# A change to a kernel

A Trainium2 kernel in raw Bass. Each change is traced through the code before it is run; then its result is given, and at the end why.

## The inputs

From the reference program:

~~~python
kernel_name = 'mk_decoder_postln_d1_seqx_r8_61fc00'
~~~

The reference program's inputs, by name, type and shape:

~~~text
x: float32 [4, 256, 256]
ctx_1024: float32 [4, 256, 128]
L0_attn_weight_qkv: float32 [3072, 256]
L0_attn_weight_proj: float32 [256, 2048]
L0_xattn_in_proj_w: float32 [256, 128]
L0_xattn_conv_w: float32 [256, 1, 4]
L0_xattn_conv_b: float32 [256]
L0_xattn_x_proj_w: float32 [40, 256]
L0_xattn_dt_proj_w: float32 [256, 8]
L0_xattn_dt_proj_b: float32 [256]
L0_xattn_A_log: float32 [256, 16]
L0_xattn_D: float32 [256]
L0_ffn_W_up: float32 [256, 256]
L0_ffn_W_down: float32 [256, 256]
L0_ffn_W_gate: float32 [8, 256]
L0_ffn_W_expert: float32 [256, 256]
~~~

## The kernel

This version passes the check below. Parts that the changes do not touch are left out, as marked.

~~~python
from contextlib import ExitStack
import concourse.bass as bass
from concourse import mybir
ALU = mybir.AluOpType
ACT = mybir.ActivationFunctionType
AX = mybir.AxisListType
F32 = mybir.dt.float32
F16 = mybir.dt.float16
BF16 = mybir.dt.bfloat16
I32 = mybir.dt.int32
P = 128
B, S, HID = 4, 256, 256
# ... lines 13 to 15 left out
NG = B * NKV
T = B * S
KT = HID // P
DM, NS, DC, DTR = 128, 16, 4, 8
DT = 256 // P
NE = 8
EPS = 1e-5
PE, ACTE, DVE, POOL = (mybir.EngineType.PE, mybir.EngineType.Activation, mybir.EngineType.DVE, mybir.EngineType.Pool)
LAG = 3
PE_TILE = DT * (NG - 1 - LAG) - 1
TILES = DT * NS
# ... lines 27 to 34 left out
def decoder_kernel(nc, xT, x, wqkvT, wpT, ctxT, inT, conv_w, conv_b, xprojT, dtT, dt_b, A_log, D_skip,
                   upT, downT, gateT, expert, out):
    bc_rows = nc.dram_tensor("bc_rows", (2 * NS, T), F32, kind="Internal").ap()
    with ExitStack() as ctx:
        def sb(name, shape, dt=F32):
            return ctx.enter_context(nc.sbuf_tensor(name, shape, dt))
        def sem(name):
            return ctx.enter_context(nc.semaphore(name))
        xT_f = sb("xT_f", [P, KT, T])
# ... lines 44 to 51 left out
        resid = sb("resid", [P, B * KT, HID])
# ... lines 53 to 74 left out
        a_mat = sb("a_mat", [P, DT, NS])
        d_col = sb("d_col", [P, DT])
        u = sb("u", [P, DT, T])
        dt = sb("dt", [P, DT, T])
        du = sb("du", [P, DT, T])
        y_acc = sb("y_acc", [P, DT, T])
# ... lines 81 to 91 stand in the diff
        rstd = sb("rstd", [P, 2 * B])
        veps = sb("veps", [P, 2 * B])
# ... lines 94 to 99 left out
        top_r = sb("top_r", [P, 2 * B, 1])
        rw = sb("rw", [P, 2 * B, 2])
# ... lines 102 to 107 stand in the diff
        x2T = wq_flat[:, 4096:6144].rearrange("p (k t) -> p k t", k=KT)
        wp_flat = wp_f[:].rearrange("p h n -> p (h n)")
        hidden = wp_flat[:, 0:2048].rearrange("p (k t) -> p k t", k=KT)
        res3 = wp_flat[:, 2048:4096].rearrange("p (t n) -> p t n", n=HID)
        res2 = y_acc[:].rearrange("p j (t n) -> p (j t) n", n=HID)
        y_ps = ctx.enter_context(nc.psum_tensor("y_ps", [P, 4, 512], F32))
        bank = [y_ps[:, n, :] for n in range(4)]
        bank += [ctx.enter_context(nc.psum_tensor(f"bank{n}", [P, 512], F32))[:] for n in range(4, 8)]
        ps_s0 = bank[0][:].rearrange("p (h t) -> p h t", h=QPG)
        ps_s1 = [bank[1 + n][:].rearrange("p (h t) -> p h t", h=2) for n in range(2)]
        ps_proj, ps_o = bank[4], bank[7]
        ps_pt = [bank[5], bank[6]]
        x_loaded, x_rest_loaded = sem("x_loaded"), sem("x_rest_loaded")
# ... lines 121 to 126 stand in the diff
        wq_hi_done, wq_lo_done = sem("wq_hi_done"), sem("wq_lo_done")
        wp_hi_done, wp_lo_done = sem("wp_hi_done"), sem("wp_lo_done")
        in_done, pad_done, conv0_done, conv1_done, u_done = (sem("in_done"), sem("pad_done"), sem("conv0_done"),
                                                             sem("conv1_done"), sem("u_done"))
        xp_done, xdbl_done, dtp_done, dt_out = sem("xp_done"), sem("xdbl_done"), sem("dtp_done"), sem("dt_out")
        sp_exp, sp_ln, series0, a_exp, a_done = sem("sp_exp"), sem("sp_ln"), sem("series0"), sem("a_exp"), sem("a_done")
        series1, dt_log, dt_ready, du_done = sem("series1"), sem("dt_log"), sem("dt_ready"), sem("du_done")
        qk_ready, v_ready, qk_hi, qkv_out = sem("qk_ready"), sem("v_ready"), sem("qk_hi"), sem("qkv_out")
        scores_ready, max_done, exp_done = sem("scores_ready"), sem("max_done"), sem("exp_done")
        rsum_ready, probs_ready = sem("rsum_ready"), sem("probs_ready")
# ... lines 137 to 157 stand in the diff
            wq_v = wqkvT.rearrange("(k p) n -> p k n", p=P)
            wp_v = wpT.rearrange("(h p) n -> p h n", p=P)
            sp.dma_start(ctx_sb, ctxT).then_inc(ctx_loaded, 16)
            sp.dma_start(in_w[:], inT).then_inc(ctx_loaded, 16)
            sp.dma_start(xT_f[:, :, 0:S], xT_v[:, :, 0:S]).then_inc(x_loaded, 16)
            sp.dma_start(wqkv_f[:, :, 0:GW], wq_v[:, :, 0:GW]).then_inc(wq0_loaded, 16)
            sp.dma_start(cw[:], conv_w.rearrange("(j p) k -> p j k", p=P)).then_inc(cw_loaded, 16)
            sp.dma_start(wqkv_f[:, :, GW:2 * GW], wq_v[:, :, GW:2 * GW]).then_inc(wq1_loaded, 16)
            sp.dma_start(wp_f[:, 0:QPG, :], wp_v[:, 0:QPG, :]).then_inc(wp0_loaded, 16)
            with nc.allow_non_contiguous_dma(reason="three short columns"):
                sp.dma_start(cb[:], conv_b.rearrange("(j p) -> p j", p=P)).then_inc(scanw_loaded, 16)
                sp.dma_start(dtb[:], dt_b.rearrange("(j p) -> p j", p=P)).then_inc(scanw_loaded, 16)
                sp.dma_start(d_col[:], D_skip.rearrange("(j p) -> p j", p=P)).then_inc(scanw_loaded, 16)
            sp.dma_start(xp_w[:], xprojT.rearrange("(j p) n -> p j n", p=P)).then_inc(scanw_loaded, 16)
            sp.dma_start(dt_w[:], dtT).then_inc(scanw_loaded, 16)
            sp.dma_start(a_mat[:], A_log.rearrange("(j p) n -> p j n", p=P)).then_inc(scanw_loaded, 16)
            sp.dma_start(wqkv_f[:, :, 2 * GW:], wq_v[:, :, 2 * GW:]).then_inc(wq_loaded, 16)
# ... lines 175 to 201 stand in the diff
                sp.dma_start(out_v[b], res3[:, 2 * b:2 * b + 2, :]).then_inc(out_stored, 16)
            sp.wait_ge(out_stored, 16 * B)
        @block.tensor
        def _(pe):
# ... lines 206 to 217 left out
            def q_unit(i, pair):
                b, g = batch_group(i)
                for n in range(2):
                    m = products(ps_qkv(i, pair)[:, n * S:(n + 1) * S], wq(g, (2 * pair + n) * D), xt(b * S, S))
                m.then_inc(qk_ready, 1)
# ... lines 223 to 246 left out
            def transposes(i, h):
                k = 4 * i + h
                pe.wait_ge(probs_ready, k + 1)
                if not (isinstance(k, int) and k < 2):
                    pe.wait_ge(pt_out, k - 1)
                o = ps_pt[h % 2]
                pe.transpose(o[:, 0:P], e_sb[:, h, 0:P], ident[:])
                pe.transpose(o[:, P:2 * P], e_sb[:, h, P:2 * P], ident[:])
                pe.transpose(o[:, 2 * P:3 * P], e_sb[:, h, 2 * P:3 * P], ident[:]).then_inc(pt_ready, 1)
# ... lines 256 to 295 left out
            q_unit(0, 1)
            k_unit(0)
            v_unit(0)
            pe.wait_ge(qkv_out, 3)
            pe.wait_ge(consts_b, 2)
# ... lines 301 to 308 stand in the diff
                pv(i, 0)
# ... lines 310 to 326 stand in the diff
                if not last:
                    pe.wait_ge(qkv_out, 4 * i + 7)
                    pe.wait_ge(exp_done, 4 * i + 4)
                    scores(i + 1)
                    at("v")
# ... lines 332 to 335 left out
            def in_step0(place):
# ... lines 337 to 346 left out
                elif place == "end":
                    pe.wait_ge(xdbl_done, 2)
            def in_step1(place):
                if place == "q01":
# ... lines 351 to 357 stand in the diff
                elif place == "end":
                    pe.wait_ge(dt_out, 2)
                    pe.wait_ge(wq_lo_done, NKV)
# ... lines 361 to 374 stand in the diff
            step(0, at=in_step0)
            step(1, at=in_step1)
            step(2, at=in_step2)
            with loop(PE, 3, NG - 1) as i:
                step(i)
            def add_tile(m):
                j = m % DT
                if m < PE_TILE + DT:
                    pe.wait_ge(exp_done, 4 * NG)
# ... lines 384 to 392 stand in the diff
                for c in range(2):
# ... lines 394 to 400 stand in the diff
                for a in range(2):
                    for j in range(2):
                        m = pe.transpose(bank[4 + b][:, a * HID + j * P:a * HID + (j + 1) * P],
                                         gated[:, 2 * b + j, a * P:(a + 1) * P], ident[:])
                m.then_inc(gT_ready, 1)
            def x2_transposes(b):
# ... lines 407 to 413 stand in the diff
                pe.wait_ge(x2T_ready, b + 1)
                for o in range(2):
                    for k in range(KT):
# ... lines 417 to 449 stand in the diff
                act.wait_ge(in_done, 2 * j + c + 1)
                act.activation(x_pad[:, j, 2 * c:2 * c + 2, DC - 1:],
                               bank[4 + 2 * j + c][:].rearrange("p (b l) -> p b l", b=2), ACT.Copy).then_inc(pad_done, 1)
            def wq_high(g):
                w = slice(g * GW, (g + 1) * GW)
                act.activation(wqkv_hi[:, :, w], wqkv_f[:, :, w], ACT.Copy, scale=W_SCALE).then_inc(wq_hi_done, 1)
            act.wait_ge(x_loaded, 16)
            act.activation(xT_hi[:, :, 0:S], xT_f[:, :, 0:S], ACT.Copy).then_inc(x_hi_done, 1)
# ... lines 458 to 465 left out
            def qk_high(i, unit):
                act.wait_ge(qk_ready, 3 * i + unit + 1)
                o, n = ((q_hi[:, 0:512], 512), (q_hi[:, 512:1024], 512), (k_hi[:], 256))[unit]
                act.activation(o, ps_qkv(i, unit)[:, 0:n], ACT.Copy, scale=QK_OUT).then_inc(qk_hi, 1)
# ... lines 470 to 483 left out
            def o_high(i, pair):
                act.wait_ge(pv_done, 4 * i + 2 * pair + 2)
                if not (isinstance(i, int) and i == 0):
                    act.wait_ge(proj_done, 2 * i + pair - 1)
                act.activation(o_hi[:, 2 * pair:2 * pair + 2, :].rearrange("p h s -> p (h s)"), ps_o[:],
                               ACT.Copy).then_inc(o_hi_done, 1)
            def scan_decay(n, j):
                act.wait_ge(scan_done, 2 * n + j + 1)
                act.activation(decay[:, j, :].rearrange("p (b l) -> p b l", b=B)[:, :, 1:],
                               dt[:, j, :].rearrange("p (b l) -> p b l", b=B)[:, :, 1:], ACT.Exp,
                               scale=a_mat[:, j, bass.ds(n, 1)]).then_inc(decay_ready, 1)
            for unit in range(3):
                qk_high(0, unit)
# ... lines 497 to 500 left out
            def step(i, slot, last=False):
                pt_copy(i, 0)
                pt_copy(i, 1)
                if not last:
# ... lines 505 to 514 stand in the diff
                slot("o")
                o_high(i, 1)
                if not last:
                    for h in range(QPG):
                        exps(i + 1, h)
                slot("end")
            def in_step0(slot):
                if slot == "k":
                    act.wait_ge(x_rest_loaded, 16)
                    act.activation(xT_hi[:, :, S:], xT_f[:, :, S:], ACT.Copy).then_inc(x_hi_done, 1)
                    act.wait_ge(scanw_loaded, 16 * 6)
                    act.activation(a_mat[:], a_mat[:], ACT.Exp).then_inc(a_exp, 1)
                if slot == "o":
                    act.wait_ge(conv0_done, DC)
                    act.activation(u[:, 0, :], decay[:, 0, :], ACT.Silu, bias=cb[:, 0:1]).then_inc(u_done, 1)
                    act.wait_ge(conv1_done, 2 * DC - 1)
                    act.activation(u[:, 1, :], decay[:, 1, :], ACT.Silu, bias=cb[:, 1:2]).then_inc(u_done, 1)
# ... lines 532 to 536 left out
            def dt_copy(j, c):
                act.wait_ge(dtp_done, 2 * j + c + 1)
                w = slice(c * 512, (c + 1) * 512)
                act.activation(decay[:, j, w], bank[5 + c][:], ACT.Abs, bias=dtb[:, j:j + 1])
                act.activation(du[:, j, w], bank[5 + c][:], ACT.Relu, bias=dtb[:, j:j + 1]).then_inc(dt_out, 1)
            def soft_exp(j):
                act.wait_ge(dt_out, 2 * j + 2)
                act.activation(decay[:, j, :], decay[:, j, :], ACT.Exp, scale=-1.0).then_inc(sp_exp, 1)
            def soft_log(j):
# ... lines 546 to 571 stand in the diff
            step(1, in_step1)
            step(2, in_step2)
            step(LAG, in_step3)
            with loop(ACTE, LAG + 1, NG - 1) as i:
                step(i, scan_slots(i - LAG))
# ... lines 577 to 591 left out
            for b in range(B):
                act.wait_ge(x1_ready, 2 * b + 2)
                act.activation(z_silu[:, 2 * b:2 * b + 2, :], resid[:, 2 * b:2 * b + 2, :], ACT.Silu).then_inc(z_ready, 1)
# ... lines 595 to 601 stand in the diff
                act.activation(hidden[:, :, b * S:(b + 1) * S], bank[4 + b].rearrange("p (k s) -> p k s", k=KT),
                               ACT.Relu).then_inc(relu_done, 1)
            def route_exps(b):
                act.wait_ge(route, 7 * b + 3)
                act.activation(top_e[:, 2 * b:2 * b + 2, :], top_d[:, 2 * b:2 * b + 2, :], ACT.Exp).then_inc(route_exp, 1)
            def last_norm(b):
                act.wait_ge(shift_done, B + b + 1)
# ... lines 609 to 626 stand in the diff
            dve.tensor_tensor(xT_lo[:, :, 0:S], xT_f[:, :, 0:S], xT_hi[:, :, 0:S], ALU.subtract).then_inc(x_lo_done, 1)
            def wq_low(g):
                dve.wait_ge(wq_hi_done, g + 1)
                w = slice(g * GW, (g + 1) * GW)
                dve.scalar_tensor_tensor(out=wqkv_lo[:, :, w], in0=wqkv_f[:, :, w], scalar=W_SCALE, in1=wqkv_hi[:, :, w],
                                         op0=ALU.mult, op1=ALU.subtract).then_inc(wq_lo_done, 1)
            def wp_low(g):
                dve.wait_ge(wp_hi_done, g + 1)
                w = slice(g * QPG, (g + 1) * QPG)
                dve.scalar_tensor_tensor(out=wp_lo[:, w, :], in0=wp_f[:, w, :], scalar=W_SCALE, in1=wp_hi[:, w, :],
                                         op0=ALU.mult, op1=ALU.subtract).then_inc(wp_lo_done, 1)
# ... lines 638 to 663 left out
            def normalise_probs(i, h):
                dve.wait_ge(exp_done, 4 * i + h + 1)
                dve.reciprocal(rsum[:, h, :], esum[:, h, :]).then_inc(rsum_ready, 1)
                dve.wait_ge(rsum_ready, 4 * i + h + 1)
                dve.tensor_scalar(e_sb[:, h, 0:P], e_sb[:, h, 0:P], rsum[:, h, 0:1], None, ALU.mult)
                dve.tensor_scalar(e_sb[:, h, P:], e_sb[:, h, P:], rsum[:, h, 1:2], None, ALU.mult).then_inc(probs_ready, 1)
            def add_projection(i):
# ... lines 671 to 674 left out
                dve.scalar_tensor_tensor(out=r, in0=ps_proj[:], scalar=Y_OUT, in1=r, op0=ALU.mult,
                                         op1=ALU.add).then_inc(proj_added, 1)
# ... lines 677 to 681 left out
            def scan(n, j):
                m = 2 * n + j
                dve.wait_ge(decay_ready, m + 1)
                dve.wait_ge(drive_ready, m + 1)
                if isinstance(m, int) and m >= PE_TILE + DT:
                    dve.wait_ge(ysum_done, m - DT - PE_TILE + 1)
                else:
                    dve.wait_ge(acc_done, m + 1)
                dve.tensor_tensor_scan(h_st[:, j, 0:T], decay[:, j, :], drive[:, j, :], 0.0, ALU.mult,
                                       ALU.add).then_inc(scan_done, 1)
            def times_c(n, j):
                dve.wait_ge(scan_done, 2 * n + j + 3)
                dve.wait_ge(c_loaded, 16 * n + 16)
                dve.tensor_tensor(h_st[:, j, 0:T], h_st[:, j, 0:T], c_row[:, bass.ds(n & 1, 1), :].rearrange("p a t -> p (a t)"),
                                  ALU.mult).then_inc(hc_ready, 1)
            conv_tap(0)
            wq_low(0)
# ... lines 699 to 707 left out
            def step(i, slot, last=False):
# ... lines 709 to 720 left out
                if not last:
                    qkv_low(i + 1, 2)
                slot(3)
                o_low(i, 1)
# ... lines 725 to 732 stand in the diff
                dve.tensor_scalar(r, e, 1.0 / 3.0, -0.5, ALU.mult, ALU.add).then_inc(series0, 1)
                dve.wait_ge(series0, 1)
                dve.tensor_tensor(r, r, e, ALU.mult).then_inc(series0, 1)
                dve.wait_ge(series0, 2)
                dve.scalar_tensor_tensor(out=r, in0=r, scalar=1.0, in1=e, op0=ALU.add, op1=ALU.mult).then_inc(series0, 1)
            def softplus(j):
# ... lines 739 to 743 left out
                dve.wait_ge(sp_ln, j + 1)
                dve.copy_predicated(dt[:, j, :], small.bitcast(I32), r).then_inc(dt_log, 1)
                dve.wait_ge(dt_log, 2 * j + 2)
                dve.tensor_tensor(dt[:, j, :], dt[:, j, :], du[:, j, :], ALU.add).then_inc(dt_ready, 1)
                dve.memset(decay[:, j, :].rearrange("p (b l) -> p b l", b=B)[:, :, 0:1], 0.0).then_inc(scan_done, 1)
            def in_step0(slot):
                if slot == 0:
                    wp_low(0)
                if slot == 1:
                    conv_tap(2)
                    conv_tap(3)
                if slot == 2:
                    wq_low(2)
                    dve.wait_ge(a_exp, 1)
                    dve.tensor_scalar(a_mat[:], a_mat[:], -1.0, None, ALU.mult).then_inc(a_done, 1)
                if slot == 3:
# ... lines 760 to 766 stand in the diff
                if slot == 2:
                    wp_low(3)
            def in_step2(slot):
                if slot == 0:
                    series_of_tile0()
# ... lines 772 to 780 stand in the diff
                        (scan, times_c)[s % 2](*((n - 1, 1) if s < 2 else (n, 0)))
                return slot
            step(0, in_step0)
            step(1, in_step1)
            step(2, in_step2)
# ... lines 786 to 788 left out
            def batch_moments(buf, nth, b):
                n, two = B * nth + b, slice(2 * b, 2 * b + 2)
                for t in (2 * b, 2 * b + 1):
                    dve.bn_stats(stats[:, t, :], buf[:, t, :]).then_inc(st_done, 1)
                dve.wait_ge(st_done, 2 * n + 2)
                for t in (2 * b, 2 * b + 1):
                    dve.bn_aggr(mv[:, t, :], stats[:, t, :]).then_inc(mv_done, 1)
                dve.wait_ge(mv_done, 2 * n + 2)
                dve.tensor_scalar(veps[:, two], mv[:, two, 1], EPS, None, ALU.add).then_inc(veps_done, 1)
            def mean_shift(nth, b):
                two = slice(2 * b, 2 * b + 2)
                dve.wait_ge(rstd_done, B * nth + b + 1)
                dve.scalar_tensor_tensor(out=shift[:, two], in0=mv[:, two, 0], scalar=-1.0, in1=rstd[:, two],
                                         op0=ALU.mult, op1=ALU.mult).then_inc(shift_done, 1)
            def normalise(buf, nth, b, done):
                dve.wait_ge(rstd_done, B * nth + b + 1)
                for t in (2 * b, 2 * b + 1):
                    dve.tensor_scalar(buf[:, t, :], buf[:, t, :], mv[:, t, 0:1], rstd[:, t:t + 1], ALU.subtract,
                                      ALU.mult).then_inc(done, 1)
            def in_last_step(slot):
                scan_slots(NG - 1 - LAG)(slot)
                if slot == 2:
                    batch_moments(resid, 0, 0)
                    batch_moments(resid, 0, 1)
            step(NG - 1, in_last_step, last=True)
            batch_moments(resid, 0, 2)
# ... lines 815 to 821 stand in the diff
                elif m == PE_TILE + 3:
                    add_projection(NG - 1)
                    dve.wait_ge(proj_added, NG)
# ... lines 825 to 853 stand in the diff
                dve.reciprocal(top_r[:, two, :], top_s[:, two, :]).then_inc(route, 1)
                dve.wait_ge(route, n + 5)
                dve.tensor_tensor(rw[:, two, :], top_e[:, two, :], top_r[:, two, :].broadcast_to((P, 2, 2)),
# ... lines 857 to 878 stand in the diff
            pool.memset(mask_f[:], 0.0).then_inc(consts, 1)
# ... lines 880 to 889 left out
            def wq_high(g):
                w = slice(g * GW, (g + 1) * GW)
                pool.tensor_scalar(wqkv_hi[:, :, w], wqkv_f[:, :, w], W_SCALE, 1.0, ALU.mult, ALU.mult).then_inc(wq_hi_done, 1)
            def wp_high(g):
                w = slice(g * QPG, (g + 1) * QPG)
                pool.tensor_scalar(wp_hi[:, w, :], wp_f[:, w, :], W_SCALE, 1.0, ALU.mult, ALU.mult).then_inc(wp_hi_done, 1)
# ... lines 896 to 920 left out
            for k in range(KT):
                pool.tensor_tensor(xT_lo[:, k, S:], xT_f[:, k, S:], xT_hi[:, k, S:], ALU.subtract).then_inc(x_rest_lo, 1)
            pool.wait_ge(scanw_loaded, 16 * 6)
            for j in range(DT):
                pool.wait_ge(u_done, j + 1)
                pool.tensor_scalar(y_acc[:, j, :], u[:, j, :], d_col[:, j:j + 1], 1.0, ALU.mult, ALU.mult).then_inc(acc_done, 1)
# ... lines 927 to 940 stand in the diff
            pool.wait_ge(series1, 1)
            pool.tensor_tensor(r, r, e, ALU.mult).then_inc(series1, 1)
            pool.wait_ge(series1, 2)
# ... lines 944 to 962 stand in the diff
                    if DT * (n + 1) + j == PE_TILE + 4:
                        for b in range(B - 1):
# ... lines 965 to 971 stand in the diff
           L0_xattn_x_proj_w, L0_xattn_dt_proj_w, L0_xattn_dt_proj_b, L0_xattn_A_log, L0_xattn_D, L0_ffn_W_up, L0_ffn_W_down,
# ... lines 973 to 995 left out
~~~

## The check

Each version is built for the chip and then run in the instruction-level simulator with its race detector on. The run must end, and the outputs must be finite and agree with the reference within bounds. A version can fail by a data race, a semaphore race, a deadlock, NaN or inf, wrong values, a read of memory that it has not written, or a refusal by the build. The simulator fills memory that was never written with NaN and refuses most reads of bytes that still belong to an earlier tile. The race detector takes semaphore waits and drains, with what follows from them, as order. Queue order serves between TensorE's matmuls and transposes, except in the row-tile case below; on another engine it does not order a compute instruction's write after an earlier compute instruction's read, whatever the distance. It also counts as data races, when nothing orders them, two engines on one PSUM bank and 32-partition quadrant, reads included; two matmuls from different row tiles of one tiling mode into one bank and quadrant; and two Pool instructions in which different Q7 cores both read or both write the same 16 partitions, the cores being counted from each operand's start partition. A wait on an engine's compute instruction covers its earlier compute instructions. Most reads of SBUF or PSUM bytes last written under another tensor's name are refused, padding included.

## Change 1, to the kernel above

~~~diff
--- before.py
+++ after.py
@@ -81,11 +81,9 @@
         decay = sb("decay", [P, DT, T])
         drive = sb("drive", [P, DT, T])
         h_st = sb("h_st", [P, DT, B * (S + DC - 1)])
-        b_row = sb("b_row", [P, T])
+        b_row = sb("b_row", [P, 2, T])
         c_row = sb("c_row", [P, 2, T])
         xdbl = sb("xdbl", [DTR + 2 * NS, T])
-        up_w = sb("up_w", [P, KT, HID])
-        down_w = sb("down_w", [P, KT, HID])
         exp_w = sb("exp_w", [P, KT, HID + NE])
         stats = sb("stats", [P, 2 * B, 6])
         mv = sb("mv", [P, 2 * B, 2])
@@ -102,6 +100,8 @@
         rw_sum = sb("rw_sum", [P, 2 * B, 1])
         ctx_sb = du[:, 0, :]
         x_pad = h_st[:].rearrange("p j (b l) -> p j b l", b=B)
+        up_w = xT_f[:, :, 0:HID]
+        down_w = xT_f[:, :, HID:2 * HID]
         wq_flat = wqkv_f[:].rearrange("p k n -> p (k n)")
         z_silu = wq_flat[:, 0:2048].rearrange("p (t n) -> p t n", n=HID)
         gated = wq_flat[:, 2048:4096].rearrange("p (t n) -> p t n", n=HID)
@@ -121,6 +121,7 @@
         wq0_loaded, wq1_loaded, wq_loaded = sem("wq0_loaded"), sem("wq1_loaded"), sem("wq_loaded")
         wp0_loaded, wp_loaded = sem("wp0_loaded"), sem("wp_loaded")
         ctx_loaded, cw_loaded, scanw_loaded, late_loaded = sem("ctx_loaded"), sem("cw_loaded"), sem("scanw_loaded"), sem("late_loaded")
+        ffn_loaded = sem("ffn_loaded")
         bc_stored, b_loaded, c_loaded, out_stored = sem("bc_stored"), sem("b_loaded"), sem("c_loaded"), sem("out_stored")
         pad_zeroed, consts, consts_b = sem("pad_zeroed"), sem("consts"), sem("consts_b")
         x_hi_done, x_lo_done, x_rest_lo = sem("x_hi_done"), sem("x_lo_done"), sem("x_rest_lo")
@@ -137,21 +138,22 @@
         pt_ready, pt_out = sem("pt_ready"), sem("pt_out")
         pv_done, o_hi_done, o_lo_done = sem("pv_done"), sem("o_hi_done"), sem("o_lo_done")
         proj_done, proj_added = sem("proj_done"), sem("proj_added")
-        decay_ready, drive_ready, scan_done, hc_ready, acc_done, ysum_done = (
-            sem("decay_ready"), sem("drive_ready"), sem("scan_done"), sem("hc_ready"), sem("acc_done"), sem("ysum_done"))
+        decay_ready, drive_ready, scan_done, hc_ready, hc_last, acc_done, ysum_done = (
+            sem("decay_ready"), sem("drive_ready"), sem("scan_done"), sem("hc_ready"), sem("hc_last"), sem("acc_done"), sem("ysum_done"))
         st_done, mv_done, veps_done = sem("st_done"), sem("mv_done"), sem("veps_done")
         rstd_done, shift_done = sem("rstd_done"), sem("shift_done")
         x1_ready, z_ready, gated_ready, gT_ready, res2_ready = (sem("x1_ready"), sem("z_ready"), sem("gated_ready"),
                                                                 sem("gT_ready"), sem("res2_ready"))
         x2_ready, x2T_ps, x2T_ready = sem("x2_ready"), sem("x2T_ps"), sem("x2T_ready")
         up_done, relu_done, expert_done, down_done = sem("up_done"), sem("relu_done"), sem("expert_done"), sem("down_done")
-        route, route_exp, mix_done = sem("route"), sem("route_exp"), sem("mix_done")
+        route, route_exp = sem("route"), sem("route_exp")
+        expert_mixed, shared_mixed = sem("expert_mixed"), sem("shared_mixed")
         y_ready, y_last_ready = sem("y_ready"), sem("y_last_ready")
         def ps_qkv(i, unit):
             return bank[3 + unit if isinstance(i, int) and i == 0 else 3]
         block = ctx.enter_context(nc.Block())
-        def loop(engine, start, end):
-            return nc.Fori(start, end, engines=[engine], hint_back_edge=True)
+        def loop(engine, start, end, step=1):
+            return nc.Fori(start, end, step, engines=[engine], hint_back_edge=True)
         @block.sync
         def _(sp):
             xT_v = xT.rearrange("(k p) t -> p k t", p=P)
@@ -175,27 +177,36 @@
             sp.dma_start(wp_f[:, QPG:, :], wp_v[:, QPG:, :]).then_inc(wp_loaded, 16)
             sp.dma_start(xT_f[:, :, S:], xT_v[:, :, S:]).then_inc(x_rest_loaded, 16)
             sp.dma_start(resid[:], x.rearrange("(t p) n -> p t n", p=P)).then_inc(late_loaded, 16)
-            sp.dma_start(up_w[:], upT.rearrange("(k p) n -> p k n", p=P)).then_inc(late_loaded, 16)
-            sp.dma_start(down_w[:], downT.rearrange("(k p) n -> p k n", p=P)).then_inc(late_loaded, 16)
             sp.dma_start(exp_w[:, :, HID:], gateT.rearrange("(k p) n -> p k n", p=P)).then_inc(late_loaded, 16)
             sp.dma_start(exp_w[:, :, 0:HID], expert.rearrange("(k p) n -> p k n", p=P)).then_inc(late_loaded, 16)
+            sp.wait_ge(x_rest_lo, 2)
+            sp.dma_start(up_w, upT.rearrange("(k p) n -> p k n", p=P)).then_inc(ffn_loaded, 16)
+            sp.dma_start(down_w, downT.rearrange("(k p) n -> p k n", p=P)).then_inc(ffn_loaded, 16)
             sp.wait_ge(xdbl_done, 2)
             sp.dma_start(bc_rows, xdbl[DTR:, :]).then_inc(bc_stored, 16)
             sp.wait_ge(bc_stored, 16)
-            sp.dma_start(b_row[:], bc_rows[0:1, :].broadcast_to((P, T))).then_inc(b_loaded, 16)
+            sp.dma_start(b_row[:, 0, :], bc_rows[0:1, :].broadcast_to((P, T))).then_inc(b_loaded, 16)
             sp.dma_start(c_row[:, 0, :], bc_rows[NS:NS + 1, :].broadcast_to((P, T))).then_inc(c_loaded, 16)
+            sp.wait_ge(b_loaded, 16)
+            sp.dma_start(b_row[:, 1, :], bc_rows[1:2, :].broadcast_to((P, T))).then_inc(b_loaded, 16)
             sp.wait_ge(c_loaded, 16)
             sp.dma_start(c_row[:, 1, :], bc_rows[NS + 1:NS + 2, :].broadcast_to((P, T))).then_inc(c_loaded, 16)
-            with sp.Fori(1, NS - 2, 2) as n:
+            looped = NS - 4
+            with sp.Fori(1, looped - 1, 2) as n:
                 for m in range(2):
-                    sp.wait_ge(drive_ready, 2 * n + 2 * m)
-                    sp.dma_start(b_row[:], bc_rows[bass.ds(n + m, 1), :].broadcast_to((P, T))).then_inc(b_loaded, 16)
-                    sp.wait_ge(c_loaded, 16 * n + 16 * (m + 1))
-                    sp.wait_ge(hc_ready, 2 * n + 2 * m)
+                    sp.wait_ge(drive_ready, 2 * n + (2 * m + 1))
+                    sp.dma_start(b_row[:, m, :], bc_rows[bass.ds(n + (1 + m), 1), :].broadcast_to((P, T))
+                                 ).then_inc(b_loaded, 16)
+                    sp.wait_ge(hc_ready, 2 * n + (2 * m + 1))
                     sp.dma_start(c_row[:, m, :], bc_rows[bass.ds(n + (NS + 1 + m), 1), :].broadcast_to((P, T))
                                  ).then_inc(c_loaded, 16)
-            sp.wait_ge(drive_ready, 2 * NS - 2)
-            sp.dma_start(b_row[:], bc_rows[NS - 1:NS, :].broadcast_to((P, T))).then_inc(b_loaded, 16)
+            for s in range(looped, NS):
+                sp.wait_ge(b_loaded, 16 * s)
+                sp.wait_ge(drive_ready, 2 * (s - 1))
+                sp.dma_start(b_row[:, s % 2, :], bc_rows[s:s + 1, :].broadcast_to((P, T))).then_inc(b_loaded, 16)
+                sp.wait_ge(c_loaded, 16 * s)
+                sp.wait_ge(hc_ready, 2 * (s - 1))
+                sp.dma_start(c_row[:, s % 2, :], bc_rows[NS + s:NS + s + 1, :].broadcast_to((P, T))).then_inc(c_loaded, 16)
             out_v = out.rearrange("b (a p) n -> b p a n", p=P)
             for b in range(B):
                 sp.wait_ge(y_ready if b < B - 1 else y_last_ready, 2 * b + 2 if b < B - 1 else 2)
@@ -301,8 +312,10 @@
             scores(0)
             def step(i, last=False, at=lambda place: None):
                 transposes(i, 0)
+                if isinstance(i, int) and i == 0:
+                    pe.wait_ge(qkv_out, 4)
+                transposes(i, 1)
                 pe.wait_ge(qkv_out, 4 * i + 4)
-                transposes(i, 1)
                 at("q01")
                 if not last:
                     q_unit(i + 1, 0)
@@ -310,17 +323,16 @@
                 pv(i, 1)
                 at("pv1")
                 transposes(i, 2)
+                if not last:
+                    pe.wait_ge(qkv_out, 4 * i + 5)
+                    q_unit(i + 1, 1)
                 transposes(i, 3)
-                if not last:
-                    pe.wait_ge(qkv_out, 4 * i + 5)
-                    at("q23")
-                    q_unit(i + 1, 1)
                 at("pr01")
                 project(i, 0)
-                at("k")
                 if not last:
                     pe.wait_ge(qkv_out, 4 * i + 6)
                     k_unit(i + 1)
+                at("pv2")
                 pv(i, 2)
                 pv(i, 3)
                 at("pv3")
@@ -351,7 +363,7 @@
                     pe.wait_ge(wq_lo_done, 3)
                 elif place == "pr01":
                     pe.wait_ge(wp_lo_done, 2)
-                elif place == "k":
+                elif place == "pv2":
                     pe.wait_ge(pt_out, 2 * QPG)
                     dt_proj(0, 0)
                     dt_proj(0, 1)
@@ -361,14 +373,14 @@
                     pe.wait_ge(wp_lo_done, NKV)
                     pe.wait_ge(x_rest_lo, 2)
             def in_step2(place):
-                if place == "k":
+                if place == "pv2":
                     pe.wait_ge(pt_out, 3 * QPG)
                     dt_proj(1, 0)
                     dt_proj(1, 1)
                 elif place == "end":
                     pe.wait_ge(dt_out, 4)
             def in_last_step(place):
-                if place == "k":
+                if place == "pv2":
                     add_tile(PE_TILE)
                 elif place == "pr23":
                     add_tile(PE_TILE + 1)
@@ -384,9 +396,12 @@
                     pe.wait_ge(qkv_out, 4 * NG)
                 pe.wait_ge(hc_ready, m + 1)
                 for c in range(2):
+                    if c == 1 and m == TILES - 1:
+                        pe.wait_ge(hc_last, 1)
                     a = pe.matmul(y_ps[:, 2 * j + c, :], ident[:], h_st[:, j, c * 512:(c + 1) * 512],
                                   start=m < PE_TILE + DT, stop=m >= TILES - DT)
-                a.then_inc(ysum_done, 1)
+                    if c == 1 or m == TILES - 1:
+                        a.then_inc(ysum_done, 1)
             step(NG - 1, last=True, at=in_last_step)
             pe.wait_ge(acc_done, DT + PE_TILE)
             for j in range(DT):
@@ -394,7 +409,8 @@
                     pe.matmul(y_ps[:, 2 * j + c, :], ident[:], y_acc[:, j, c * 512:(c + 1) * 512], start=False, stop=False)
             for m in range(PE_TILE + 2, TILES):
                 add_tile(m)
-            pe.wait_ge(late_loaded, 16 * 5)
+            pe.wait_ge(late_loaded, 16 * 3)
+            pe.wait_ge(ffn_loaded, 32)
             pe.wait_ge(proj_added, NG)
             for b in range(B):
                 pe.wait_ge(gated_ready, b + 1)
@@ -407,7 +423,7 @@
                 pe.wait_ge(x2_ready, 2 * b + 2)
                 for k in range(KT):
                     for a in range(2):
-                        m = pe.transpose(bank[b][:, k * S + a * P:k * S + (a + 1) * P],
+                        m = pe.transpose(bank[4 + b][:, k * S + a * P:k * S + (a + 1) * P],
                                          res2[:, 2 * b + a, k * P:(k + 1) * P], ident[:])
                 m.then_inc(x2T_ps, 1)
             def up(b):
@@ -417,33 +433,28 @@
                         m = pe.matmul(bank[4 + b][:, o * S:(o + 1) * S], up_w[:, k, o * P:(o + 1) * P],
                                       x2T[:, k, b * S:(b + 1) * S], start=k == 0, stop=k == KT - 1)
                 m.then_inc(up_done, 1)
-            def expert_and_down(b):
+            def expert_and_gate(b):
                 for t in (2 * b, 2 * b + 1):
-                    if t < 4:
-                        pe.wait_ge(x2T_ready, t + 1)
-                    else:
-                        pe.wait_ge(mix_done, 4 * ((t - 4) // 2) + t % 2 + 1)
+                    if t >= 4:
+                        pe.wait_ge(expert_mixed, t - 3)
                     for k in range(KT):
                         m = pe.matmul(bank[t % 4][:, 0:HID + NE], x2T[:, k, t * P:(t + 1) * P], exp_w[:, k, :],
                                       start=k == 0, stop=k == KT - 1)
                     m.then_inc(expert_done, 1)
+            def down(b):
                 pe.wait_ge(relu_done, b + 1)
                 for t in (2 * b, 2 * b + 1):
                     for k in range(KT):
                         m = pe.matmul(bank[4 + b][:, (t % 2) * HID:(t % 2 + 1) * HID], hidden[:, k, t * P:(t + 1) * P],
                                       down_w[:, k, :], start=k == 0, stop=k == KT - 1)
                 m.then_inc(down_done, 1)
-            x2_transposes(0)
-            x2_transposes(1)
-            up(0)
-            x2_transposes(2)
-            up(1)
-            x2_transposes(3)
-            up(2)
-            expert_and_down(0)
-            up(3)
-            for b in range(1, B):
-                expert_and_down(b)
+            for b in range(B):
+                x2_transposes(b)
+                up(b)
+                if b:
+                    down(b - 1)
+                expert_and_gate(b)
+            down(B - 1)
         @block.scalar
         def _(act):
             def pad(j, c):
@@ -505,10 +516,10 @@
                     qk_high(i + 1, 0)
                 o_high(i, 0)
                 pt_copy(i, 2)
+                slot("q23")
+                if not last:
+                    qk_high(i + 1, 1)
                 pt_copy(i, 3)
-                if not last:
-                    slot("q23")
-                    qk_high(i + 1, 1)
                 slot("k")
                 if not last:
                     qk_high(i + 1, 2)
@@ -546,26 +557,29 @@
                 act.wait_ge(sp_exp, j + 1)
                 act.activation(dt[:, j, :], decay[:, j, :], ACT.Ln, bias=1.0).then_inc(sp_ln, 1)
             def in_step1(slot):
-                if slot == "k":
+                if slot == "o":
                     dt_copy(0, 0)
                     dt_copy(0, 1)
+            def in_step2(slot):
+                if slot == "q23":
                     soft_exp(0)
-            def in_step2(slot):
                 if slot == "k":
+                    soft_log(0)
+                if slot == "o":
                     dt_copy(1, 0)
                     dt_copy(1, 1)
                     soft_exp(1)
-                if slot == "o":
-                    soft_log(0)
+            def in_step3(slot):
+                if slot == "q23":
+                    act.wait_ge(a_done, 1)
+                    act.wait_ge(dt_ready, 1)
+                    scan_decay(0, 0)
+                if slot == "k":
                     soft_log(1)
                     act.preload_act_table(ACT.Exp)
-            def in_step3(slot):
-                if slot == "k":
-                    act.wait_ge(a_done, 1)
-                    act.wait_ge(dt_ready, 1)
-                if slot == "o":
+                if slot == "end":
                     act.wait_ge(dt_ready, 2)
-                scan_slots(0)(slot)
+                    scan_decay(0, 1)
             def scan_slots(n):
                 return lambda slot: scan_decay(n, "ko".index(slot)) if slot in "ko" else None
             step(0, in_step0)
@@ -595,7 +609,7 @@
             act.preload_act_table(ACT.Exp)
             def x2T_copy(b):
                 act.wait_ge(x2T_ps, b + 1)
-                act.activation(x2T[:, :, b * S:(b + 1) * S], bank[b].rearrange("p (k s) -> p k s", k=KT),
+                act.activation(x2T[:, :, b * S:(b + 1) * S], bank[4 + b].rearrange("p (k s) -> p k s", k=KT),
                                ACT.Copy).then_inc(x2T_ready, 1)
             def relu(b):
                 act.wait_ge(up_done, b + 1)
@@ -609,18 +623,15 @@
                 for t in (2 * b, 2 * b + 1):
                     act.activation(res3[:, t, :], res3[:, t, :], ACT.Identity, bias=shift[:, t:t + 1],
                                    scale=rstd[:, t:t + 1]).then_inc(y_ready, 1)
-            x2T_copy(0)
-            x2T_copy(1)
-            relu(0)
-            x2T_copy(2)
-            relu(1)
-            x2T_copy(3)
-            relu(2)
-            route_exps(0)
-            relu(3)
-            for b in range(1, B):
-                route_exps(b)
-                last_norm(b - 1)
+            for b in range(B):
+                x2T_copy(b)
+                if b:
+                    route_exps(b - 1)
+                relu(b)
+            last_norm(0)
+            last_norm(1)
+            route_exps(B - 1)
+            last_norm(2)
         @block.vector
         def _(dve):
             dve.wait_ge(x_hi_done, 1)
@@ -725,8 +736,8 @@
                 if not last:
                     row_max(i + 1)
                     normalise_probs(i + 1, 0)
+                    normalise_probs(i + 1, 1)
                     v_copy(i + 1)
-                    normalise_probs(i + 1, 1)
             def series_of_tile0():
                 e, r = decay[:, 0, :], drive[:, 0, :]
                 dve.wait_ge(sp_exp, 1)
@@ -760,7 +771,7 @@
                     wp_low(1)
             def in_step1(slot):
                 if slot == 0:
-                    dve.wait_ge(late_loaded, 16 * 5)
+                    dve.wait_ge(late_loaded, 16 * 3)
                     wq_low(3)
                 if slot == 1:
                     wp_low(2)
@@ -772,9 +783,9 @@
                 if slot == 3:
                     softplus(0)
             def in_step3(slot):
-                if slot == 1:
+                scan_slots(0)(slot)
+                if slot == 3:
                     softplus(1)
-                scan_slots(0)(slot)
             def scan_slots(n):
                 def slot(s):
                     if s >= 2 or not (isinstance(n, int) and n == 0):
@@ -815,7 +826,8 @@
             for m in range(PE_TILE + 2, TILES):
                 n, j = divmod(m, DT)
                 scan(n, j)
-                times_c(n, j)
+                if m < TILES - 1:
+                    times_c(n, j)
                 if m == PE_TILE + 2:
                     for b in range(B - 1):
                         mean_shift(0, b)
@@ -825,29 +837,33 @@
                     batch_moments(resid, 0, B - 1)
                 elif m == PE_TILE + 4:
                     mean_shift(0, B - 1)
-            dve.wait_ge(ysum_done, TILES - PE_TILE)
+            dve.wait_ge(scan_done, TILES + 2)
+            dve.wait_ge(c_loaded, 16 * NS)
+            for c in range(2):
+                w = slice(c * 512, (c + 1) * 512)
+                dve.tensor_tensor(h_st[:, DT - 1, w], h_st[:, DT - 1, w], c_row[:, (NS - 1) % 2, w],
+                                  ALU.mult).then_inc(hc_last if c else hc_ready, 1)
             gate_in = y_ps[:].rearrange("p (j c) (b l) -> p (c b) j l", j=DT, b=2)
             for b in range(B):
                 dve.wait_ge(z_ready, b + 1)
+                dve.wait_ge(ysum_done, TILES - PE_TILE + b // 2)
                 dve.tensor_tensor(gated[:, 2 * b:2 * b + 2, :], gate_in[:, b, :, :], z_silu[:, 2 * b:2 * b + 2, :],
                                   ALU.mult).then_inc(gated_ready, 1)
             dve.wait_ge(x1_ready, 2 * B)
-            for b in range(B):
+            def second_residual(b):
+                dve.wait_ge(gT_ready, b + 1)
+                dve.tensor_tensor(res2[:, 2 * b:2 * b + 2, :], bank[4 + b].rearrange("p (a n) -> p a n", a=2),
+                                  resid[:, 2 * b:2 * b + 2, :], ALU.add).then_inc(res2_ready, 1)
+            def gates(b):
                 two = slice(2 * b, 2 * b + 2)
-                dve.wait_ge(gT_ready, b + 1)
-                dve.tensor_tensor(res2[:, two, :], bank[4 + b].rearrange("p (a n) -> p a n", a=2),
-                                  resid[:, two, :], ALU.add).then_inc(res2_ready, 1)
-                dve.wait_ge(res2_ready, b + 1)
-                batch_moments(res2, 1, b)
-                normalise(res2, 1, b, x2_ready)
-            for b in range(B):
-                n, two = 7 * b, slice(2 * b, 2 * b + 2)
                 for t in (2 * b, 2 * b + 1):
                     dve.wait_ge(expert_done, t + 1)
                     dve.max(top[:, t, :], bank[t % 4][:, HID:HID + NE]).then_inc(route, 1)
-                dve.wait_ge(route, n + 2)
+                dve.wait_ge(route, 7 * b + 2)
                 dve.tensor_tensor(top_d[:, two, :], top[:, two, 0:2], top[:, two, 0:1].broadcast_to((P, 2, 2)),
                                   ALU.subtract).then_inc(route, 1)
+            def routing_weights(b):
+                n, two = 7 * b, slice(2 * b, 2 * b + 2)
                 dve.wait_ge(route_exp, b + 1)
                 dve.tensor_tensor(top_s[:, two, :], top_e[:, two, 0:1], top_e[:, two, 1:2], ALU.add).then_inc(route, 1)
                 dve.wait_ge(route, n + 4)
@@ -857,22 +873,48 @@
                                   ALU.mult).then_inc(route, 1)
                 dve.wait_ge(route, n + 6)
                 dve.tensor_tensor(rw_sum[:, two, :], rw[:, two, 0:1], rw[:, two, 1:2], ALU.add).then_inc(route, 1)
-                dve.wait_ge(route, n + 7)
+            def mix_expert(b):
+                dve.wait_ge(route, 7 * b + 7)
                 dve.wait_ge(x2_ready, 2 * b + 2)
                 for t in (2 * b, 2 * b + 1):
                     dve.scalar_tensor_tensor(out=res3[:, t, :], in0=bank[t % 4][:, 0:HID], scalar=rw_sum[:, t, :],
-                                             in1=res2[:, t, :], op0=ALU.mult, op1=ALU.add).then_inc(mix_done, 1)
+                                             in1=res2[:, t, :], op0=ALU.mult, op1=ALU.add).then_inc(expert_mixed, 1)
+            def mix_shared(b):
                 dve.wait_ge(down_done, b + 1)
-                dve.wait_ge(mix_done, 4 * b + 2)
-                for t in (2 * b, 2 * b + 1):
-                    dve.tensor_tensor(res3[:, t, :], bank[4 + b][:, (t % 2) * HID:(t % 2 + 1) * HID], res3[:, t, :],
-                                      ALU.add).then_inc(mix_done, 1)
-                dve.wait_ge(mix_done, 4 * b + 4)
+                dve.wait_ge(expert_mixed, 2 * b + 2)
+                r = res3[:, 2 * b:2 * b + 2, :].rearrange("p a n -> p (a n)")
+                dve.tensor_tensor(r, bank[4 + b], r, ALU.add).then_inc(shared_mixed, 1)
+            def last_moments(b):
+                dve.wait_ge(shared_mixed, b + 1)
                 batch_moments(res3, 2, b)
+            second_residual(0)
+            for b in range(B):
+                dve.wait_ge(res2_ready, b + 1)
+                batch_moments(res2, 1, b)
                 if b < B - 1:
-                    mean_shift(2, b)
-                else:
-                    normalise(res3, 2, b, y_last_ready)
+                    second_residual(b + 1)
+                normalise(res2, 1, b, x2_ready)
+                if b == B - 1:
+                    last_moments(0)
+                if b:
+                    gates(b - 1)
+                    if b == B - 1:
+                        mean_shift(2, 0)
+                    routing_weights(b - 1)
+                    mix_expert(b - 1)
+                if b > 1:
+                    mix_shared(b - 2)
+            last_moments(1)
+            mix_shared(2)
+            mean_shift(2, 1)
+            last_moments(2)
+            gates(3)
+            mean_shift(2, 2)
+            routing_weights(3)
+            mix_expert(3)
+            mix_shared(3)
+            last_moments(3)
+            normalise(res3, 2, 3, y_last_ready)
         @block.gpsimd
         def _(pool):
             pool.memset(x_pad[:, :, :, 0:DC - 1], 0.0).then_inc(pad_zeroed, 1)
@@ -927,14 +969,17 @@
             def dt_u(j):
                 pool.wait_ge(dt_ready, j + 1)
                 pool.tensor_tensor(du[:, j, :], dt[:, j, :], u[:, j, :], ALU.mult).then_inc(du_done, 1)
-            def drive_in(n, j):
+            def drive_in(n, j, half):
                 pool.wait_ge(b_loaded, 16 * n + 16)
                 pool.wait_ge(scan_done, 2 * n + j + 1)
-                pool.tensor_tensor(drive[:, j, :], du[:, j, :], b_row[:], ALU.mult).then_inc(drive_ready, 1)
+                pool.tensor_tensor(drive[:, j, :], du[:, j, :], b_row[:, half, :], ALU.mult).then_inc(drive_ready, 1)
             def accumulate(n, j):
                 pool.wait_ge(hc_ready, 2 * n + j + 1)
                 pool.wait_ge(acc_done, 2 * n + j + 1)
                 pool.tensor_tensor(y_acc[:, j, :], y_acc[:, j, :], h_st[:, j, 0:T], ALU.add).then_inc(acc_done, 1)
+            dt_u(0)
+            pool.wait_ge(du_done, 1)
+            drive_in(0, 0, 0)
             e, r = decay[:, 1, :], drive[:, 1, :]
             pool.wait_ge(sp_exp, 2)
             pool.tensor_scalar(r, e, 1.0 / 3.0, -0.5, ALU.mult, ALU.add).then_inc(series1, 1)
@@ -944,19 +989,23 @@
             pool.tensor_scalar(r, r, 1.0, 1.0, ALU.mult, ALU.add).then_inc(series1, 1)
             pool.wait_ge(series1, 3)
             pool.tensor_tensor(r, r, e, ALU.mult).then_inc(series1, 1)
-            for j in range(DT):
-                dt_u(j)
-                pool.wait_ge(du_done, j + 1)
-                drive_in(0, j)
+            dt_u(1)
+            pool.wait_ge(du_done, 2)
+            drive_in(0, 1, 0)
             def inverse_std(nth, b):
                 n, two = B * nth + b, slice(2 * b, 2 * b + 2)
                 pool.wait_ge(veps_done, n + 1)
                 pool.tensor_tensor(rstd[:, two], veps[:, two], mhalf[:, two], ALU.pow).then_inc(rstd_done, 1)
             last = PE_TILE // DT
-            with loop(POOL, 0, last) as n:
+            with loop(POOL, 0, last // 2 * 2, 2) as n:
+                for m in range(2):
+                    for j in range(DT):
+                        accumulate(n + m, j)
+                        drive_in(n + m + 1, j, (m + 1) % 2)
+            for n in range(last // 2 * 2, last):
                 for j in range(DT):
                     accumulate(n, j)
-                    drive_in(n + 1, j)
+                    drive_in(n + 1, j, (n + 1) % 2)
             accumulate(last, 0)
             for n in range(last, NS - 1):
                 for j in range(DT):
@@ -965,7 +1014,7 @@
                             inverse_std(0, b)
                     elif DT * (n + 1) + j == PE_TILE + 6:
                         inverse_std(0, B - 1)
-                    drive_in(n + 1, j)
+                    drive_in(n + 1, j, (n + 1) % 2)
             for b in range(B, 3 * B):
                 inverse_std(*divmod(b, B))
 def kernel(x, ctx_1024, L0_attn_weight_qkv, L0_attn_weight_proj, L0_xattn_in_proj_w, L0_xattn_conv_w, L0_xattn_conv_b,
~~~

### Trace

1. Inventory, in diff order.
 - b_row becomes [P,2,T]; up_w and down_w become views of xT_f columns 0:256 and 256:512.
 - New semaphores are ffn_loaded, hc_last, expert_mixed and shared_mixed; mix_done goes. loop gets a step argument.
 - SP: late_loaded gets 3 DMAs, ffn_loaded 2. B and C rows alternate over two slots, with new waits and a four-row tail.
 - PE: step order (transposes, q_unit 1, "pv2"), a split last add_tile, x2 transposes in bank[4+b], and separate down.
 - ACT: q23, k, o and end slots rearranged for steps 1, 2 and 3; new tail.
 - DVE: v_copy after normalise_probs(i+1,1); late_loaded 48; in_step3 has scan_slots(0) first and softplus(1) moved from slot 1 to slot 3; split last times_c; new tail order.
 - Pool: drive_in takes a half; tile 0 drive is issued before the tile 1 series; the loop steps by 2.

2. up_w over xT_f. Can a reader of xT_f still be running? SP waits `x_rest_lo, 2`, which is Pool's subtract over S:. The hi copy of the rest on ACT sits in step 0 slot "k", after qk_high(0, ...), which follows PE's products and so the first batch. Pool's wait on that copy is among lines left out. Both views carry the name xT_f, and the new DMAs count 32 on ffn_loaded, which PE awaits. No fault shows in the printed lines.

3. SP row loads. NG is 16 (wq_low and wp_low run to g=3, so NKV=4), PE_TILE=2*12-1=23, TILES=32. looped=12 gives n=1,3,5,7,9. For n=1, m=0, row 2 goes to slot 0 after drive_ready 3, meaning drives (0,0), (0,1), (1,0). Drive (1,0) waited b_loaded 32, so row 1 had landed and no two B loads share a count. For n=1, m=1, row 3 goes to slot 1 after drive_ready 5. For n=9, m=1, row 11 waits 21, which is past drives (10,0). The tail s=12..15 waits b_loaded 16s and drive_ready 2(s-1): 22 to 28. C rows follow the same arithmetic with hc_ready, and times_c(r-1,0) waited c_loaded 16r. Slot parity matches `(m + 1) % 2` on Pool for even n.

4. Pool loop. last=11, so n=0,2,..,8 feeds drives 1 to 10; the static n=10 feeds 11; accumulate(11,0) follows, then drives 12 to 15. Each row is produced once, so the ranges are sound.

5. PE order with banks. For i=0, transposes(0,1) writes bank 6, which holds the v unit, and `pe.wait_ge(qkv_out, 4)` precedes it. For i>=1 the v unit is in bank 3, guarded by 4i+4 before q_unit(i+1,0). ACT now copies qk_high(i+1,1) before pt_copy(i,3), matching q_unit(i+1,1) before transposes(i,3).

6. ACT step 1: dt_copy(0, c) moves to "o", after dt_proj at "pv2". PE waits dt_out 2 only at "end". soft_exp(0) moves to step 2 slot "q23". DVE's series_of_tile0 in step 2 slot 0 waits `sp_exp, 1`. Does slot 0 stand before normalise_probs(2,2)? ACT reaches q23 only after pt_copy(2,2), so that order would close a circle. The DVE lines 709 to 720 are left out, so this stays undecided.

7. The moved softplus(1). What does scan_done hold at each wait? Its printed increments are the memset at the end of softplus(j), and each scan. softplus(0) runs in step 2 slot 3: scan_done=1.
 In step 3, `scan_slots(0)(slot)` does nothing for slots 0 and 1 since n is 0. At slot 2, s%2=0 selects scan(0,0): it needs decay_ready 1, drive_ready 1 and acc_done 1.

8. Can scan(0,0) start? ACT step 3 q23 issues scan_decay(0,0) after a_done 1, dt_ready 1 and scan_done 1. Pool does dt_u(0) after dt_ready 1, then drive_in(0,0,0), whose waits are b_loaded 16 and scan_done 1. These are fillable, and scan(0,0) raises scan_done to 2.

9. At slot 3, in_step3 first calls scan_slots(0)(3), which is times_c(0,0). Its first line is `dve.wait_ge(scan_done, 2 * n + j + 3)`, so it needs 3. The count is 2: one memset plus one scan. The third increment would be softplus(1)'s memset, but `if slot == 3: softplus(1)` comes after on the same DVE queue. Before the change softplus(1) ran at slot 1, so scan(0,0) made it 3.

10. Could another increment lift scan_done to 3? The five lines of softplus that are left out are one candidate. Every consumer is built on an offset of two: drive_in waits 2n+j+1 for scan(n-1,j), and the new final wait is `scan_done, TILES + 2` = 34, i.e. 32 scans and two memsets. An extra early increment would break those waits in the passing code too. scan(0,1) comes at the following step. Nothing else fills it.

11. Consequence: DVE stays on times_c(0,0). dt_ready remains 1, so ACT's `act.wait_ge(dt_ready, 2)` at "end" and Pool's dt_u(1) stay blocked, and PE then lacks DVE's outputs. Pool's drive_in(0,1,0) and ACT's scan_decay(0,1) would each wait scan_done 2, a value scan(0,0) could now supply, but both sit behind dt_ready 2 and are not reached.

12. The tail, briefly. hc_last 1 guards the second half of the last tile; ysum_done ends at 32-23+1=10, and DVE awaits 9 and 10. bank[4+b] passes among transposes, up and down through x2T_ready, relu_done and down_done. expert_mixed t-3 frees bank t%4. No fault shows there, and it lies beyond the stop.

13. Weighing: the wait in step 9 is unmet on every schedule, as its missing increment follows it on the same queue. The possible circle of step 6 would be the same kind of failure, earlier. No earlier race is seen. The forecast is a hang at times_c(0,0) in step 3.

Verdict before the run: it deadlocks (chance of passing: 3 in 100).

### Result

The version deadlocked.

~~~text
DeadlockException: Deadlock detected!
simulate(): machine quiescent with 6 timeline(s) still parked — deadlock:
  Core 0: DVE waits for an instruction of its own.
  The program has branches, so an instruction said to be still to come may never run.
  Core 0: DVE is stuck at I-1887 (EventSemaphore, just before kernel.py:706): scan_done (Sem162) is 2 and must be >= 3. DVE I-1897 (Memset, kernel.py:759) would add 1, but comes 6 instructions after this wait, on the same engine; 11 more instructions would add to it.
  Core 0: ACT is stuck at I-1452 (EventSemaphore, just before kernel.py:485): max_done (Sem149) is 12 and must be >= 13. DVE I-1901 (TensorReduce, kernel.py:674) would add 1, but comes 8 instructions after I-1887, where DVE is stuck; 5 more instructions would add to it.
  Core 0: PE is stuck at I-2613 (FusedRegOps, just before kernel.py:221): o_lo_done (Sem157) is 7 and must be >= 8. DVE I-1899 (TensorTensor, kernel.py:690) would add 1, but comes 7 instructions after I-1887, where DVE is stuck; 4 more instructions would add to it.
  Core 0: PL is stuck at I-2443 (TensorTensor, kernel.py:971): dt_ready (Sem142) is 1 and must be >= 2. DVE I-1896 (TensorTensor, kernel.py:758) would add 1, but comes 5 instructions after I-1887, where DVE is stuck.
  Core 0: SP is stuck at I-2590 (FusedRegOps, just before kernel.py:198): drive_ready (Sem161) is 1 and must be >= 3. PL I-2447 (TensorTensor, kernel.py:975) would add 1, but comes 2 instructions after I-2443, where PL is stuck; 14 more instructions would add to it.
~~~

## Trying a fix

Step 9 found it: DVE parks in `times_c(0, 0)` with scan_done 2 of 3, and the Memset 6 instructions later is the one ending `softplus(1)`. The order inside `in_step3` set it off. This repair puts that memset ahead of the wait, keeping `softplus(1)` in slot 3.

~~~diff
--- before.py
+++ after.py
@@ -784,7 +784,7 @@
                     softplus(0)
             def in_step3(slot):
-                scan_slots(0)(slot)
                 if slot == 3:
                     softplus(1)
+                scan_slots(0)(slot)
             def scan_slots(n):
                 def slot(s):
~~~

The queue now runs `scan(0, 0)`, `softplus(1)`, `times_c(0, 0)`, so scan_done reaches 3 before the wait. ACT issues `soft_log(1)` at "k", before `qk_high(4, 2)`, and likely needs nothing from slot 3. The risks are a scratch operand among the left-out softplus lines that overlaps `h_st[:, 0, :]`, and `scan_decay(0, 1)`, which may pass on 2 before the memset but writes other columns. The tail has not been run yet; passing is likely. Chance of passing: 86 in 100.

The patched version passed the check.

The patched version passed, so DVE gets past `times_c(0, 0)` and the rest of the kernel runs; it was not run on a chip. The patch cures the fault. It gives up the start of that product ahead of `softplus(1)`, and keeps `scan(0, 0)` ahead and the rest of the change. The lines of `soft_log(1)` are printed and wait only for `sp_exp`. That ACT gets to them without slot 3, and that no scratch operand of `softplus(1)` overlaps `h_st[:, 0, :]`, rested on left-out lines; the pass bears both out.

## Why change 1 failed

A wait cannot be met by an increment behind it on its own in-order queue: the code and the message carry that rule. The offset of three in `times_c` assumes that both memsets have counted. Before the change `softplus(1)` in slot 1 saw to that. A chip would hang too: the Trainium skill's page "Debugging Trainium Hangs" lists unsatisfiable semaphore waits as a cause. The chip hang itself is not run.

The trace in hindsight. The verdict was right, by the true cause; steps 7 to 9 decided it.

Step 11 is false where it says that ACT's `act.wait_ge(dt_ready, 2)` at "end" stays blocked. ACT never gets there: it is parked earlier on `max_done`, likely in `exps` of the next batch, and `slot("end")` follows those calls.

The doubt of step 6 is settled: DVE got past `series_of_tile0` in step 2, so that circle does not exist. Step 10 leaned on left-out lines of `softplus`; the message's count of 2 bears it out. Step 2 leaned on left-out Pool lines, and step 12 looked at a tail beyond the stop. The pass of the patched version shows no fault at either place in the simulator.

To carry over. When a producer that increments a shared counter moves later on its queue, recount every wait with a fixed offset on that counter, starting with waits on the same engine that now come before it.
